# A change to a kernel

A Trainium2 kernel in raw Bass. Each change is traced through the code before it is run; then its result is given, and at the end why.

## The inputs

From the reference program:

~~~python
kernel_name = 'mk_adaln_d1_jaxref_r8_9651f8'
~~~

The reference program's inputs, by name, type and shape:

~~~text
L0_attn_x: float32 [16, 256, 128]
L0_attn_Wq: float32 [128, 128]
L0_attn_bq: float32 [128]
L0_attn_Wk: float32 [128, 128]
L0_attn_bk: float32 [128]
L0_attn_Wv: float32 [128, 128]
L0_attn_bv: float32 [128]
L0_attn_Wo: float32 [128, 128]
L0_attn_bo: float32 [128]
L0_attn_W1: float32 [128, 512]
L0_attn_b1: float32 [512]
L0_attn_W2: float32 [512, 128]
L0_attn_b2: float32 [128]
L0_attn_g1: float32 [128]
L0_attn_beta1: float32 [128]
L0_attn_g2: float32 [128]
L0_attn_beta2: float32 [128]
L0_ffn_W_r: float32 [128, 128]
L0_ffn_W_k: float32 [128, 128]
L0_ffn_W_v: float32 [128, 128]
L0_ffn_mu_r: float32 [128]
L0_ffn_mu_k: float32 [128]
L0_c: float32 [16, 128]
L0_wmod: float32 [128, 768]
~~~

## The kernel

This version passes the check below. Parts that the changes do not touch are left out, as marked.

~~~python
from contextlib import ExitStack
import numpy as np
import concourse.bass as bass
from concourse import mybir
F32 = mybir.dt.float32
BF16 = mybir.dt.bfloat16
ALU = mybir.AluOpType
ACT = mybir.ActivationFunctionType
S, L, D = 16, 256, 128
NC = L // 128
H, DH = 16, 8
FF = 4
# ... lines 13 to 19 stand in the diff
    with ExitStack() as ctx:
        def sb(name, shape, dt=F32):
            return ctx.enter_context(nc.sbuf_tensor(name, shape, dt))
        def sem(name):
            return ctx.enter_context(nc.semaphore(name))
        banks = [ctx.enter_context(nc.psum_tensor(f"bank{i}", [128, 512], F32)) for i in range(8)]
        wq, wk, wv, wo = (sb(n, [128, D]) for n in ("wq", "wk", "wv", "wo"))
        w1 = sb("w1", [128, FF * 128])
        w2 = sb("w2", [128, FF, D])
        wmod = sb("wmod", [128, 6 * D])
        mix_w = sb("mix_w", [128, 3, D])
        mix_wT = sb("mix_wT", [128, 3 * D])
# ... lines 32 to 46 stand in the diff
        gate_sign = sb("gate_sign", [S, 2, D])
        gate_pos = sb("gate_pos", [S, 2, D])
        gate_size = sb("gate_size", [S, 2, D])
        gates = sb("gates", [S, 2, D])
        mod_rows = sb("mod_rows", [S, 4, D])
# ... lines 52 to 60 left out
        x_all = sb("x_all", [128, S * NC, D])
        bv_row = [sb(f"bv_row{p}", [128, D]) for p in range(2)]
        gm_rows = [sb(f"gm_rows{p}", [128, 3, D]) for p in range(2)]
        n1 = [sb(f"n1_{p}", [128, NC, D]) for p in range(2)]
        hT = [sb(f"hT{p}", [128, L]) for p in range(2)]
        exp_k = sb("exp_k", [128, NC, D])
        k_sb = sb("k_sb", [128, NC, D])
        exp_q = sb("exp_q", [128, L])
        qT = sb("qT", [128, L])
        a_sb = sb("a_sb", [128, D + 1])
        wv_mod = sb("wv_mod", [128, D])
        ksum = a_sb[:, D:D + 1]
        kv_raw = sb("kv_raw", [128, D])
        kvs = sb("kvs", [128, D + H])
        den = sb("den", [128, NC, H])
        rden = sb("rden", [128, NC, H])
        att = sb("att", [128, NC, D])
        attT = sb("attT", [128, L])
        ny = sb("ny", [128, NC, D])
        x1T = sb("x1T", [128, L])
        hid = sb("hid", [128, FF, L])
        z1 = sb("z1", [128, NC, D])
# ... lines 83 to 92 stand in the diff
        wv_gate = sb("wv_gate", [128, D])
# ... lines 94 to 103 stand in the diff
        row_loaded, bias_loaded, rows_stored = map(sem, ("row_loaded", "bias_loaded", "rows_stored"))
        bv_in = [sem(f"bv_in{p}") for p in range(2)]
        gm_in = [sem(f"gm_in{p}") for p in range(2)]
# ... lines 107 to 125 stand in the diff
        out_dram = out.rearrange("s (c p) d -> s p c d", p=128)
        def chunked(bank):
            return bank[:, 0:NC * D].rearrange("p (c d) -> p c d", c=NC)
        def steps(eng, step):
            for t in range(STEPS_DEEP + 1):
                step(0, t)
            with eng.Fori(STEPS_DEEP // 2, S // 2 - 1) as j:
                for off in (1, 2):
# ... lines 134 to 139 stand in the diff
            if isinstance(count, int):
                count = min(count, most)
                if count <= 0:
                    return
            eng.wait_ge(signal, count)
        block = ctx.enter_context(nc.Block())
        @block.sync
        def _(sp):
            sp.dma_start(x_all[:, 0:NC, :], x_dram[:, 0:NC, :]).then_inc(x_in[0], 16)
# ... lines 149 to 151 left out
            sp.dma_start(x_all[:, NC:2 * NC, :], x_dram[:, NC:2 * NC, :]).then_inc(x_in[1], 16)
            sp.dma_start(wv[:, :], a["Wv"]).then_inc(wvo_loaded, 16)
            sp.dma_start(wo[:, :], a["Wo"]).then_inc(wvo_loaded, 16)
            sp.dma_start(x_all[:, 2 * NC:4 * NC, :], x_dram[:, 2 * NC:4 * NC, :]).then_inc(x_in[2], 16)
# ... lines 156 to 159 left out
            sp.dma_start(x_all[:, 4 * NC:, :], x_dram[:, 4 * NC:, :]).then_inc(x_in[3], 16)
            sp.wait_ge(dve_setup, 8)
            sp.dma_start(scratch, mod_rows[:, :, :]).then_inc(rows_stored, 16)
            sp.wait_ge(rows_stored, 16)
            def load_bv(j, off):
# ... lines 165 to 167 left out
                need(sp, kvr_ok, s - 1)
                sp.dma_start(bv_row[p][:, :], scratch[bass.ds(s, 1), BV_ROW, :].broadcast_to([128, D])).then_inc(bv_in[p], 16)
            def load_gm(j, off):
# ... lines 171 to 173 left out
                need(sp, wvg_ok, s - 1)
                sp.dma_start(gm_rows[p][:, :, :],
                             scratch[bass.ds(s, 1), G_ROW:, :].broadcast_to([128, 3, D])).then_inc(gm_in[p], 16)
            def store(j, off):
# ... lines 178 to 180 left out
                need(sp, out_ok, s + 1)
                sp.dma_start(out_dram[bass.ds(s, 1), :, :, :].squeeze(0), out_sb[:, :, :]).then_inc(stored, 16)
# ... lines 183 to 188 left out
            sp.wait_ge(stored, 16 * S)
        @block.scalar
        def _(act):
# ... lines 192 to 195 left out
            for i, name in enumerate(("bk", "bq", "bo", "b2")):
                act.dma_start(bias3[:, i, :], a[name].rearrange("(a d) -> a d", a=1).broadcast_to([3, D])).then_inc(bias_loaded, 16)
            for i, name in enumerate(("g2", "beta2", "bv")):
                act.dma_start(row_in[:, i, :], a[name].rearrange("(a d) -> a d", a=1).broadcast_to([S, D])).then_inc(row_loaded, 16)
            act.wait_ge(pe_setup, 1)
            nc.scalar.activation(tanh_c[:, :], banks[0][:, 0:S], ACT.Tanh, scale=0.5).then_inc(act_setup, 1)
            act.wait_ge(pe_setup, 2)
            nc.scalar.activation(vec_cols[:, :], banks[5][:, 0:8], ACT.Copy).then_inc(act_setup, 1)
            act.wait_ge(pe_setup, 6)
            nc.scalar.activation(mix_wT[:, :], banks[7][:, 0:3 * D], ACT.Copy).then_inc(act_setup, 1)
            act.wait_ge(act_setup, 2)
            def col(i):
# ... lines 208 to 234 stand in the diff
                        if f == 2:
                            need(act, w1b_mm, sd + 1)
                        last = nc.scalar.activation(hid[:, f, :], banks[7 if f < 2 else 6][:, (f % 2) * L:(f % 2 + 1) * L],
# ... lines 238 to 256 stand in the diff
            nc.gpsimd.memset(ident[:, :], 0.0).then_inc(const_pool, 1)
            nc.gpsimd.memset(headmask[:, :, :], 1.0).then_inc(const_pool, 1)
            pool.wait_ge(const_pool, 2)
            nc.gpsimd.affine_select(out=ident[:, :], in_=ident[:, :], compare_op=ALU.not_equal, fill=1.0, base=0,
                                    pattern=[[-1, 128]], channel_multiplier=1).then_inc(const_pool, 1)
            nc.gpsimd.affine_select(out=headmask[:, :, :], in_=headmask[:, :, :], compare_op=ALU.is_ge, fill=0.0,
                                    base=0, pattern=[[-DH, H], [0, DH]], channel_multiplier=1).then_inc(const_pool, 1)
            pool.wait_ge(const_pool, 4)
# ... lines 265 to 277 stand in the diff
                if live(j, off - 4):
                    need(pool, stored, 16 * se, 16 * S)
                    need(pool, prod_ok, se + 1)
                    nc.gpsimd.tensor_tensor(out_sb[:, :, :], x2[off % 2][:, :, :], prod[:, :, :],
# ... lines 282 to 298 stand in the diff
                    nc.gpsimd.tensor_tensor(xb[:, :, :], x_all[:, bass.ds(NC * sd, NC), :],
# ... lines 300 to 315 stand in the diff
        def _(dve):
# ... lines 317 to 348 stand in the diff
            dve.wait_ge(const_pool, 5)
            nc.vector.tensor_scalar(bias3[:, 0:2, :], bias3[:, 0:2, :], 1.0, None, ALU.add).then_inc(parts, 1)
            dve.wait_ge(parts, 1)
            nc.vector.tensor_copy(part_hi[:, :, :], bias3[:, :, :]).then_inc(parts, 1)
            dve.wait_ge(parts, 2)
            nc.vector.tensor_tensor(rest1[:, :, :], bias3[:, :, :], part_hi[:, :, :], ALU.subtract).then_inc(parts, 1)
            dve.wait_ge(parts, 3)
            nc.vector.tensor_copy(part_mid[:, :, :], rest1[:, :, :]).then_inc(parts, 1)
            dve.wait_ge(parts, 4)
            nc.vector.tensor_tensor(rest2[:, :, :], rest1[:, :, :], part_mid[:, :, :], ALU.subtract).then_inc(parts, 1)
            dve.wait_ge(parts, 5)
            nc.vector.tensor_copy(part_lo[:, :, :], rest2[:, :, :]).then_inc(parts, 1)
            nc.vector.tensor_scalar(pick1[:, :, :], part_hi[:, :, :], ident[0:3, 0:1], None, ALU.mult).then_inc(parts, 1)
            dve.wait_ge(parts, 7)
            nc.vector.scalar_tensor_tensor(pick2[:, :, :], part_mid[:, :, :], ident[0:3, 1:2], pick1[:, :, :], ALU.mult,
                                           ALU.add).then_inc(parts, 1)
            dve.wait_ge(parts, 8)
# ... lines 366 to 373 stand in the diff
                raw = banks[2][0:S, 0:2 * D].rearrange("p (k d) -> p k d", k=2)
                nc.vector.tensor_scalar(gate_sign[:, :, :], raw, 0.0, 2.0, ALU.is_ge, ALU.mult)
                nc.vector.tensor_scalar(gate_pos[:, :, :], raw, 0.25, None, ALU.max).then_inc(dve_setup, 1)
                dve.wait_ge(dve_setup, 4)
                nc.vector.scalar_tensor_tensor(gate_size[:, :, :], raw, -1.0, gate_pos[:, :, :], ALU.mult,
                                               ALU.max).then_inc(dve_setup, 1)
                dve.wait_ge(dve_setup, 5)
                nc.vector.scalar_tensor_tensor(gates[:, :, :], gate_sign[:, :, :], -1.0, gate_size[:, :, :], ALU.add,
                                               ALU.mult).then_inc(dve_setup, 1)
                dve.wait_ge(dve_setup, 6)
                nc.vector.tensor_tensor(mod_rows[:, G_ROW, :], gates[:, 0, :], row_in[:, 0, :], ALU.mult)
                nc.vector.tensor_tensor(mod_rows[:, GB_ROW, :], gates[:, 0, :], row_in[:, 1, :], ALU.mult)
# ... lines 386 to 486 stand in the diff
            pe.wait_ge(const_pool, 5)
            pe.wait_ge(c_loaded, 16)
            nc.tensor.transpose(banks[0][:, 0:S], c_in[:, :], ident[0:S, 0:S]).then_inc(pe_setup, 1)
            pe.wait_ge(vec_loaded, 80)
            nc.tensor.transpose(banks[5][:, 0:8], vec_rows[:, :], ident[0:8, 0:8]).then_inc(pe_setup, 1)
            pe.wait_ge(dve_setup, 2)
            pe.wait_ge(wmod_loaded, 16)
            for i, chunk in enumerate((1, 4, 0, 3)):
                last = nc.tensor.matmul(banks[1][:, i * S:(i + 1) * S], wmod[:, chunk * D:(chunk + 1) * D], siluT[:, :],
                                        start=True, stop=True)
            last.then_inc(pe_setup, 1)
            for i, chunk in enumerate((2, 5)):
                last = nc.tensor.matmul(banks[2][0:S, i * D:(i + 1) * D], siluT[:, :], wmod[:, chunk * D:(chunk + 1) * D],
                                        start=True, stop=True)
# ... lines 501 to 507 stand in the diff
            last.then_inc(pe_setup, 1)
            pe.wait_ge(kq_loaded, 32)
            pe.wait_ge(w1_loaded, 16)
            pe.wait_ge(w2_loaded, 16)
            pe.wait_ge(parts, 9)
            pe.wait_ge(act_setup, 3)
            wrT, wkT = mix_wT[:, 0:D], mix_wT[:, D:2 * D]
            def transpose_in(bank, tile, signal):
                for c in range(NC):
                    last = nc.tensor.transpose(bank[:, c * 128:(c + 1) * 128], tile[:, c, :], ident[:, :])
                last.then_inc(signal, 1)
            def bias_into(bank, i):
                nc.tensor.matmul(chunked(bank), ones3[:, 0:128], bias_parts[:, i:i + 1, :].broadcast_to([3, NC, D]),
                                 start=True, stop=False)
            def residual_into(bank, tileT, c):
                return nc.tensor.matmul(bank[:, c * D:(c + 1) * D], tileT[:, c * 128:(c + 1) * 128], ident[:, :],
                                        start=False, stop=False, is_transpose=RES_TRANSPOSE)
            def feed_forward_out(f0, f1):
                for f in range(f0, f1):
                    for c in range(NC):
                        last = nc.tensor.matmul(banks[6][:, c * D:(c + 1) * D], hid[:, f, c * 128:(c + 1) * 128], w2[:, f, :],
                                                start=False, stop=(f == FF - 1 and c == NC - 1))
                return last
            def step(j, off):
                t = 2 * j + off
                sa, sb_, sd, sc, se = t, t - 1, t - 2, t - 3, t - 4
                if live(j, off):
# ... lines 535 to 552 stand in the diff
                    need(pe, wvg_ok, se + 1)
                    need(pe, kvr_ok, se + 4)
                    for c in range(NC):
                        last = nc.tensor.matmul(banks[3][:, c * D:(c + 1) * D], ksqT[:, c * 128:(c + 1) * 128], wv_gate[:, :],
                                                start=True, stop=True)
                    last.then_inc(v_mm, 1)
                if live(j, off):
                    need(pe, hT_ok, sa + 1)
                    need(pe, k_ok, sa)
                    bias_into(banks[4], 0)
                    for c in range(NC):
                        last = nc.tensor.matmul(banks[4][:, c * D:(c + 1) * D], hT[off % 2][:, c * 128:(c + 1) * 128],
                                                wk[:, :], start=False, stop=(c == NC - 1))
                    last.then_inc(k_mm, 1)
                    need(pe, q_ok, sa)
                    need(pe, tanh_ok, sa - 3)
# ... lines 569 to 577 stand in the diff
                    need(pe, reluk_ok, sd - 1)
                    for f in range(2):
                        last = nc.tensor.matmul(banks[7][:, f * L:(f + 1) * L], w1[:, f * 128:(f + 1) * 128], x1T[:, :],
                                                start=True, stop=True)
                    last.then_inc(w1a_mm, 1)
                    need(pe, z1_ok, sd)
                    for f in range(2):
# ... lines 585 to 602 stand in the diff
                        need(pe, prod_ok, se + 1)
                    else:
                        need(pe, kvr_ok, sa)
                    for c in range(NC):
                        nc.tensor.matmul(banks[3][:, 0:D], n1[off % 2][:, c, :], k_sb[:, c, :], start=(c == 0),
                                         stop=(c == NC - 1))
                    for c in range(NC):
# ... lines 610 to 615 stand in the diff
                    for c in range(NC):
                        residual_into(banks[6], x1T, c)
                    feed_forward_out(0, 2)
                if live(j, off):
                    need(pe, a_ok, sa + 1)
                    need(pe, wvm_ok, sa + 1)
                    nc.tensor.matmul(banks[3][:, 0:D], a_sb[:, 0:D], wv_mod[:, :], start=True, stop=True).then_inc(kv_mm, 1)
                if live(j, off - 2):
# ... lines 624 to 636 stand in the diff
_INS = {f"L0_attn_{n}": n for n in _NAMES}
_INS |= {f"L0_ffn_{n}": n for n in ("W_r", "W_k", "W_v", "mu_r", "mu_k")}
_INS |= {"L0_c": "c", "L0_wmod": "wmod"}
def kernel(**inputs):
# ... lines 641 to 644 left out
    for name, short in _INS.items():
        arr = np.ascontiguousarray(inputs[name])
        arrays[f"in_{name}"] = arr
        aps[short] = nc.dram_tensor(f"in_{name}", arr.shape, mybir.dt.from_np(arr.dtype), kind="ExternalInput").ap()
    out = nc.dram_tensor("out", (S, L, D), F32, kind="ExternalOutput").ap()
    scratch = nc.dram_tensor("mod_rows_dram", (S, 4, D), F32, kind="Internal").ap()
# ... lines 651 to 653 left out
~~~

## The check

Each version is built for the chip and then run in the instruction-level simulator with its race detector on. The run must end, and the outputs must be finite and agree with the reference within bounds. A version can fail by a data race, a semaphore race, a deadlock, NaN or inf, wrong values, a read of memory that it has not written, or a refusal by the build. The simulator fills memory that was never written with NaN and refuses most reads of bytes that still belong to an earlier tile. The race detector takes semaphore waits and drains, with what follows from them, as order. Queue order serves between TensorE's matmuls and transposes, except in the row-tile case below; on another engine it does not order a compute instruction's write after an earlier compute instruction's read, whatever the distance. It also counts as data races, when nothing orders them, two engines on one PSUM bank and 32-partition quadrant, reads included; two matmuls from different row tiles of one tiling mode into one bank and quadrant; and two Pool instructions in which different Q7 cores both read or both write the same 16 partitions, the cores being counted from each operand's start partition. A wait on an engine's compute instruction covers its earlier compute instructions. Most reads of SBUF or PSUM bytes last written under another tensor's name are refused, padding included.

## Change 1, to the kernel above

~~~diff
--- before.py
+++ after.py
@@ -13,7 +13,7 @@
 EPS_ATTN = 1e-6
 EPS_LN = 1e-5
 STEPS_DEEP = 4
-CA, CB, SA, SB = range(4)
+CA, CB, SA, SB, MOVE, KEEP, FIRST, KINDS = 0, 1, 2, 3, 4, 6, 8, 10
 BV_ROW, G_ROW, GB_ROW, GATE_ROW = range(4)
 ROWS = ("bq", "g1", "beta1", "b1", "mu_r", "mu_k")
 def build(nc, a, out, scratch):
@@ -32,15 +32,15 @@
         ident = sb("ident", [128, 128])
         ones = sb("ones", [128, 1])
         headmask = sb("headmask", [128, H, DH])
-        power = sb("power", [128, NC])
-        eps = sb("eps", [128, NC])
+        power = sb("power", [128, 3 * NC])
+        eps = sb("eps", [128, 3 * NC])
         ones3 = sb("ones3", [3, L], BF16)
         neg1 = sb("neg1", [128, 1])
         c_in = sb("c_in", [S, D])
         tanh_c = sb("tanh_c", [128, S])
         silu2 = sb("silu2", [128, S])
         siluT = sb("siluT", [128, S])
-        modT = sb("modT", [128, 4 * S])
+        modT = sb("modT", [128, KINDS, S])
         vec_rows = sb("vec_rows", [8, 128])
         vec_cols = sb("vec_cols", [128, 8])
         row_in = sb("row_in", [S, 3, D])
@@ -83,10 +83,8 @@
         xb = sb("xb", [128, NC, D])
         x2 = [sb(f"x2_{p}", [128, NC, D]) for p in range(2)]
         n3 = sb("n3", [128, NC, D])
-        h2T = sb("h2T", [128, 1 + L])
-        diff = sb("diff", [128, L])
-        xrT = sb("xrT", [128, L])
-        xkT = sb("xkT", [128, L])
+        keepT = sb("keepT", [128, 2, L])
+        mixT = sb("mixT", [128, 2, L])
         tanh_r = sb("tanh_r", [128, NC, D])
         relu_k = sb("relu_k", [128, L])
         ksqT = sb("ksqT", [128, L])
@@ -94,10 +92,11 @@
         prod = sb("prod", [128, NC, D])
         out_sb = sb("out_sb", [128, NC, D])
         NORMS = ("n1", "ny", "z", "n3")
-        stats = {n: sb(f"stats_{n}", [128, NC, 6]) for n in NORMS}
-        mv = {n: sb(f"mv_{n}", [128, NC, 2]) for n in NORMS}
-        vare = {n: sb(f"vare_{n}", [128, NC]) for n in NORMS}
-        rstd = {n: sb(f"rstd_{n}", [128, NC]) for n in NORMS}
+        chunks = {"n1": S * NC, "ny": NC, "z": NC, "n3": NC}
+        stats = {n: sb(f"stats_{n}", [128, chunks[n], 6]) for n in NORMS}
+        mv = {n: sb(f"mv_{n}", [128, chunks[n], 2]) for n in NORMS}
+        vare = {n: sb(f"vare_{n}", [128, chunks[n]]) for n in NORMS}
+        rstd = {n: sb(f"rstd_{n}", [128, chunks[n]]) for n in NORMS}
         x_in = [sem(f"x_in{i}") for i in range(4)]
         c_loaded, wmod_loaded, vec_loaded, kq_loaded = map(sem, ("c_loaded", "wmod_loaded", "vec_loaded", "kq_loaded"))
         wvo_loaded, w1_loaded, w2_loaded, mix_loaded = map(sem, ("wvo_loaded", "w1_loaded", "w2_loaded", "mix_loaded"))
@@ -107,19 +106,19 @@
         stored = sem("stored")
         const_pool, const_dve = sem("const_pool"), sem("const_dve")
         pe_setup, act_setup, dve_setup = sem("pe_setup"), sem("act_setup"), sem("dve_setup")
-        parts = sem("parts")
+        parts, shift_cols = sem("parts"), sem("shift_cols")
         (hT_mm, u_mm, x1T_mm, v_mm, k_mm, q_mm, attT_mm, w1a_mm, w1b_mm, h2T_mm, y_mm, aks_mm, z_mm, r_mm,
          kk_mm, kv_mm) = map(sem, ("hT_mm u_mm x1T_mm v_mm k_mm q_mm attT_mm w1a_mm w1b_mm h2T_mm y_mm aks_mm "
                                    "z_mm r_mm kk_mm kv_mm").split())
-        (hT_ok, x1T_ok, expk_ok, expq_ok, attT_ok, hida_ok, hidb_ok, h2T_ok, a_ok, tanh_ok, reluk_ok) = map(
-            sem, "hT_ok x1T_ok expk_ok expq_ok attT_ok hida_ok hidb_ok h2T_ok a_ok tanh_ok reluk_ok".split())
-        (n1_ok, ny_ok, n3_ok, k_ok, q_ok, wvm_ok, kvr_ok, den_ok, rden_ok, att_ok, z1_ok, x2_ok, mix_ok,
-         prod_ok) = map(sem, ("n1_ok ny_ok n3_ok k_ok q_ok wvm_ok kvr_ok den_ok rden_ok att_ok z1_ok x2_ok mix_ok "
+        (hT_ok, x1T_ok, wvm_ok, expk_ok, expq_ok, attT_ok, hida_ok, hidb_ok, keep_ok, a_ok, tanh_ok, reluk_ok, ksq_ok) = map(
+            sem, ("hT_ok x1T_ok wvm_ok expk_ok expq_ok attT_ok hida_ok hidb_ok keep_ok a_ok tanh_ok reluk_ok "
+                 "ksq_ok").split())
+        (n1_ok, ny_ok, n3_ok, k_ok, q_ok, kvr_ok, den_ok, rden_ok, att_ok, z1_ok, x2_ok, mix_ok,
+         prod_ok) = map(sem, ("n1_ok ny_ok n3_ok k_ok q_ok kvr_ok den_ok rden_ok att_ok z1_ok x2_ok mix_ok "
                               "prod_ok").split())
         stats_ok = {n: sem(f"stats_ok_{n}") for n in NORMS}
         mv_ok = {n: sem(f"mv_ok_{n}") for n in NORMS}
-        s16_ok, kv_ok, xb_ok, diff_ok, ksq_ok, wvg_ok, out_ok = map(
-            sem, "s16_ok kv_ok xb_ok diff_ok ksq_ok wvg_ok out_ok".split())
+        s16_ok, kv_ok, xb_ok, wvg_ok, out_ok = map(sem, "s16_ok kv_ok xb_ok wvg_ok out_ok".split())
         vare_ok = {n: sem(f"vare_ok_{n}") for n in NORMS}
         rstd_ok = {n: sem(f"rstd_ok_{n}") for n in NORMS}
         x_dram = a["x"].rearrange("s (c p) d -> p (s c) d", p=128)
@@ -134,6 +133,7 @@
                     step(j, off)
             for t in range(S - 1, S + STEPS_DEEP):
                 step(0, t)
+        batches = [(0, 1), (1, 4), (4, 7), (7, 10), (10, 13), (13, 16)]
         def live(j, off):
             return not isinstance(j, int) or 0 <= off < S
         def need(eng, signal, count, most=S):
@@ -208,27 +208,29 @@
                 return vec_cols[:, i:i + 1]
             g1_col, beta1_col = col(0), col(1)
             act.wait_ge(dve_setup, 3)
+            act.wait_ge(shift_cols, 2)
+            act.wait_ge(wvo_loaded, 32)
+            def mod_col(kind, s):
+                return modT[:, kind, bass.ds(s, 1)]
             def step(j, off):
                 t = 2 * j + off
                 sa, sb_, sd, sc = t, t - 1, t - 2, t - 3
                 if live(j, off):
                     need(act, y_mm, sa - 1)
+                    need(act, kv_mm, sa)
                     need(act, hT_mm, sa + 1)
-                    nc.scalar.activation(hT[off % 2][:, :], banks[0][:, 0:L], ACT.Identity,
-                                         scale=modT[:, bass.ds(CA * S + t, 1)],
-                                         bias=modT[:, bass.ds(SA * S + t, 1)]).then_inc(hT_ok, 1)
+                    nc.scalar.activation(hT[off % 2][:, :], banks[0][:, 0:L], ACT.Identity, scale=mod_col(CA, sa),
+                                         bias=mod_col(SA, sa)).then_inc(hT_ok, 1)
                 if live(j, off - 2):
                     need(act, x1T_mm, sd + 1)
                     nc.scalar.activation(x1T[:, :], banks[2][:, 0:L], ACT.Identity, scale=g1_col,
                                          bias=beta1_col).then_inc(x1T_ok, 1)
                 if live(j, off):
+                    nc.scalar.activation(wv_mod[:, :], wv[:, :], ACT.Copy, scale=mod_col(CA, sa)).then_inc(wvm_ok, 1)
                     need(act, k_mm, sa + 1)
                     nc.scalar.activation(exp_k[:, :, :], chunked(banks[4]), ACT.Exp, bias=neg1[:, :]).then_inc(expk_ok, 1)
                     need(act, q_mm, sa + 1)
                     nc.scalar.activation(exp_q[:, :], banks[5][:, 0:L], ACT.Exp, bias=neg1[:, :]).then_inc(expq_ok, 1)
-                if live(j, off - 1):
-                    need(act, attT_mm, sb_ + 1)
-                    nc.scalar.activation(attT[:, :], banks[0][:, 0:L], ACT.Copy).then_inc(attT_ok, 1)
                 if live(j, off - 2):
                     need(act, w1a_mm, sd + 1)
                     for f in range(FF):
@@ -238,19 +240,26 @@
                                                     ACT.Relu, bias=col(4 + f))
                         if f % 2:
                             last.then_inc(hidb_ok if f == 3 else hida_ok, 1)
-                if live(j, off - 3):
-                    need(act, h2T_mm, sc + 1)
-                    nc.scalar.activation(h2T[:, 1:1 + L], banks[2][:, 0:L], ACT.Identity,
-                                         scale=modT[:, bass.ds(CB * S + sc, 1)],
-                                         bias=modT[:, bass.ds(SB * S + sc, 1)]).then_inc(h2T_ok, 1)
+                if live(j, off - 1):
+                    need(act, attT_mm, sb_ + 1)
+                    nc.scalar.activation(attT[:, :], banks[0][:, 0:L], ACT.Copy).then_inc(attT_ok, 1)
                 if live(j, off):
                     need(act, aks_mm, sa + 1)
                     nc.scalar.activation(a_sb[:, :], banks[3][:, 0:D + 1], ACT.Copy).then_inc(a_ok, 1)
                 if live(j, off - 3):
+                    need(act, mix_ok, sc)
+                    need(act, h2T_mm, sc + 1)
+                    nc.scalar.activation(keepT[:, :, 0:1], modT[:, FIRST:FIRST + 2, bass.ds(sc, 1)], ACT.Copy)
+                    for i in range(2):
+                        last = nc.scalar.activation(keepT[:, i, 1:L], banks[2][:, 0:L - 1], ACT.Identity,
+                                                    scale=mod_col(KEEP + i, sc), bias=mod_col(SB, sc))
+                    last.then_inc(keep_ok, 1)
+                    need(act, kk_mm, sc + 1)
+                    nc.scalar.activation(relu_k[:, :], banks[7][:, 0:L], ACT.Relu).then_inc(reluk_ok, 1)
+                    need(act, reluk_ok, sc + 1)
+                    nc.scalar.activation(ksqT[:, :], relu_k[:, :], ACT.Square).then_inc(ksq_ok, 1)
                     need(act, r_mm, sc + 1)
                     nc.scalar.activation(tanh_r[:, :, :], chunked(banks[5]), ACT.Tanh, scale=0.5).then_inc(tanh_ok, 1)
-                    need(act, kk_mm, sc + 1)
-                    nc.scalar.activation(relu_k[:, :], banks[7][:, 0:L], ACT.Relu).then_inc(reluk_ok, 1)
             steps(act, step)
         @block.gpsimd
         def _(pool):
@@ -265,13 +274,19 @@
             nc.gpsimd.affine_select(out=headmask[:, :, :], in_=headmask[:, :, :], compare_op=ALU.is_ge, fill=0.0,
                                     base=DH - 1, pattern=[[DH, H], [0, DH]], channel_multiplier=-1).then_inc(const_pool, 1)
             pool.wait_ge(const_pool, 5)
-            pool.wait_ge(const_dve, 6)
-            def norm_scale(name, count):
+            pool.wait_ge(const_dve, 5)
+            def norm_scale(name, count, first=0, last=NC):
+                n = last - first
                 need(pool, mv_ok[name], count)
-                nc.gpsimd.tensor_tensor(vare[name][:, :], mv[name][:, :, 1], eps[:, :], ALU.add).then_inc(vare_ok[name], 1)
+                nc.gpsimd.tensor_tensor(vare[name][:, first:last], mv[name][:, first:last, 1], eps[:, 0:n],
+                                        ALU.add).then_inc(vare_ok[name], 1)
                 need(pool, vare_ok[name], count)
-                nc.gpsimd.tensor_tensor(rstd[name][:, :], vare[name][:, :], power[:, :], ALU.pow).then_inc(rstd_ok[name], 1)
-            norm_scale("n1", 1)
+                nc.gpsimd.tensor_tensor(rstd[name][:, first:last], vare[name][:, first:last], power[:, 0:n],
+                                        ALU.pow).then_inc(rstd_ok[name], 1)
+            def batch_scale(i):
+                norm_scale("n1", i + 1, NC * batches[i][0], NC * batches[i][1])
+            batch_scale(0)
+            batch_scale(1)
             def step(j, off):
                 t = 2 * j + off
                 sa, sb_, sd, sc, se = t, t - 1, t - 2, t - 3, t - 4
@@ -282,17 +297,6 @@
                                             ALU.add).then_inc(out_ok, 1)
                 if live(j, off - 3):
                     norm_scale("n3", sc + 1)
-                if live(j, off + 1):
-                    norm_scale("n1", sa + 2)
-                if live(j, off - 3):
-                    need(pool, h2T_ok, sc + 1)
-                    nc.gpsimd.tensor_tensor(diff[:, :], h2T[:, 1:1 + L], h2T[:, 0:L], ALU.subtract).then_inc(diff_ok, 1)
-                if live(j, off - 1):
-                    norm_scale("ny", sb_ + 1)
-                if live(j, off):
-                    need(pool, a_ok, sa + 1)
-                    nc.gpsimd.tensor_tensor(kvs[:, D:D + H], headmask[:, :, 0], ksum[:, 0:1].broadcast_to([128, H]),
-                                            ALU.mult).then_inc(s16_ok, 1)
                 if live(j, off - 2):
                     need(pool, x2_ok, sd)
                     need(pool, gm_in[off % 2], 16 * (j + (off - 2) // 2 + 1), 16 * S)
@@ -300,16 +304,23 @@
                                             gm_rows[off % 2][:, GB_ROW - 1:GB_ROW, :].broadcast_to([128, NC, D]),
                                             ALU.add).then_inc(xb_ok, 1)
                 if live(j, off):
+                    need(pool, a_ok, sa + 1)
+                    nc.gpsimd.tensor_tensor(kvs[:, D:D + H], headmask[:, :, 0], ksum.broadcast_to([128, H]),
+                                            ALU.mult).then_inc(s16_ok, 1)
+                if isinstance(j, int) and t < 4:
+                    batch_scale(2 + t)
+                if live(j, off - 1):
+                    norm_scale("ny", sb_ + 1)
+                if live(j, off - 3):
+                    need(pool, v_mm, sc)
+                    nc.gpsimd.tensor_tensor(wv_gate[:, :], mix_wT[:, 2 * D:3 * D], gm_rows[(off - 3) % 2][:, GATE_ROW - 1, :],
+                                            ALU.mult).then_inc(wvg_ok, 1)
+                if live(j, off):
                     need(pool, kvr_ok, sa + 1)
                     nc.gpsimd.tensor_tensor(kvs[:, 0:D], kv_raw[:, :], headmask[:, :, :].rearrange("p h d -> p (h d)"),
                                             ALU.mult).then_inc(kv_ok, 1)
                 if live(j, off - 2):
                     norm_scale("z", sd + 1)
-                if live(j, off - 3):
-                    need(pool, reluk_ok, sc + 1)
-                    nc.gpsimd.tensor_tensor(ksqT[:, :], relu_k[:, :], relu_k[:, :], ALU.mult).then_inc(ksq_ok, 1)
-                    nc.gpsimd.tensor_tensor(wv_gate[:, :], mix_wT[:, 2 * D:3 * D], gm_rows[(off - 3) % 2][:, GATE_ROW - 1, :],
-                                            ALU.mult).then_inc(wvg_ok, 1)
             pool.wait_ge(act_setup, 3)
             steps(pool, step)
         @block.vector
@@ -317,32 +328,39 @@
             nc.vector.memset(ones[:, :], 1.0).then_inc(const_dve, 1)
             nc.vector.memset(neg1[:, :], -1.0).then_inc(const_dve, 1)
             nc.vector.memset(ones3[:, :], 1.0).then_inc(const_dve, 1)
-            nc.vector.memset(h2T[:, 0:1], 0.0).then_inc(const_dve, 1)
             nc.vector.memset(eps[:, :], EPS_LN).then_inc(const_dve, 1)
             nc.vector.memset(power[:, :], -0.5).then_inc(const_dve, 1)
-            def norm_stats(name, source):
-                for c in range(NC):
-                    last = nc.vector.bn_stats(stats[name][:, c, :], source(c))
-                last.then_inc(stats_ok[name], 1)
-            def norm_mv(name):
-                for c in range(NC):
-                    last = nc.vector.bn_aggr(mv[name][:, c, :], stats[name][:, c, :])
-                last.then_inc(mv_ok[name], 1)
+            def norm_stats(name, source, first=0, last=NC):
+                for c in range(first, last):
+                    ins = nc.vector.bn_stats(stats[name][:, c, :], source(c))
+                ins.then_inc(stats_ok[name], 1)
+            def norm_mv(name, first=0, last=NC):
+                for c in range(first, last):
+                    ins = nc.vector.bn_aggr(mv[name][:, c, :], stats[name][:, c, :])
+                ins.then_inc(mv_ok[name], 1)
             def normalise(name, dest, source, count, signal):
                 need(dve, rstd_ok[name], count)
                 for c in range(NC):
                     last = nc.vector.tensor_scalar(dest[:, c, :], source(c), mv[name][:, c, 0:1], rstd[name][:, c:c + 1],
                                                    ALU.subtract, ALU.mult)
                 last.then_inc(signal, 1)
-            def x_chunk(j, off):
-                return lambda c: x_all[:, bass.ds(NC * (2 * j + off) + c, 1), :].squeeze(1)
+            def batch_stats(i):
+                first, last = NC * batches[i][0], NC * batches[i][1]
+                norm_stats("n1", lambda c: x_all[:, c, :], first, last)
+                dve.wait_ge(stats_ok["n1"], i + 1)
+                norm_mv("n1", first, last)
+            def normalise_x(j, off):
+                for c in range(NC):
+                    at = bass.ds(NC * (2 * j + off) + c, 1)
+                    last = nc.vector.tensor_scalar(n1[off % 2][:, c, :], x_all[:, at, :].squeeze(1),
+                                                   mv["n1"][:, at, 0], rstd["n1"][:, at], ALU.subtract, ALU.mult)
+                last.then_inc(n1_ok, 1)
             dve.wait_ge(x_in[0], 16)
-            norm_stats("n1", x_chunk(0, 0))
-            dve.wait_ge(stats_ok["n1"], 1)
-            norm_mv("n1")
+            batch_stats(0)
             dve.wait_ge(act_setup, 1)
             nc.vector.scalar_tensor_tensor(silu2[:, :], tanh_c[:, :], 1.0, banks[0][:, 0:S], ALU.add, ALU.mult).then_inc(dve_setup, 1)
-            normalise("n1", n1[0], x_chunk(0, 0), 1, n1_ok)
+            dve.wait_ge(rstd_ok["n1"], 1)
+            normalise_x(0, 0)
             dve.wait_ge(dve_setup, 1)
             nc.vector.tensor_scalar(siluT[:, :], silu2[:, :], 0.5, None, ALU.mult).then_inc(dve_setup, 1)
             dve.wait_ge(bias_loaded, 64)
@@ -366,8 +384,9 @@
             nc.vector.scalar_tensor_tensor(bias_parts[:, :, :], part_lo[:, :, :], ident[0:3, 2:3], pick2[:, :, :], ALU.mult,
                                            ALU.add).then_inc(parts, 1)
             dve.wait_ge(pe_setup, 3)
-            nc.vector.tensor_scalar(modT[:, 0:2 * S], banks[1][:, 0:2 * S], 1.0, None, ALU.add)
-            nc.vector.tensor_copy(modT[:, 2 * S:4 * S], banks[1][:, 2 * S:4 * S]).then_inc(dve_setup, 1)
+            raw_cols = banks[1][:, 0:4 * S].rearrange("p (k s) -> p k s", k=4)
+            nc.vector.tensor_scalar(modT[:, CA:CB + 1, :], raw_cols[:, CA:CB + 1, :], 1.0, None, ALU.add)
+            nc.vector.tensor_copy(modT[:, SA:SB + 1, :], raw_cols[:, SA:SB + 1, :]).then_inc(dve_setup, 1)
             def gate_rows():
                 dve.wait_ge(pe_setup, 4)
                 dve.wait_ge(row_loaded, 48)
@@ -386,101 +405,112 @@
                 nc.vector.tensor_scalar(mod_rows[:, GATE_ROW, :], gates[:, 1, :], 0.5, None, ALU.mult).then_inc(dve_setup, 1)
                 dve.wait_ge(pe_setup, 5)
                 nc.vector.tensor_tensor(mod_rows[:, BV_ROW, :], banks[3][0:S, 0:D], row_in[:, 2, :], ALU.add).then_inc(dve_setup, 1)
+            def shift_columns():
+                dve.wait_ge(act_setup, 2)
+                dve.wait_ge(dve_setup, 3)
+                for i in range(2):
+                    mu = vec_cols[:, 2 + i:3 + i]
+                    nc.vector.tensor_scalar(modT[:, FIRST + i, :], modT[:, SB, :], mu, None, ALU.mult)
+                    last = nc.vector.tensor_scalar(modT[:, MOVE + i, :], modT[:, CB, :], mu, None, ALU.mult)
+                last.then_inc(shift_cols, 1)
+                dve.wait_ge(shift_cols, 1)
+                nc.vector.tensor_tensor(modT[:, KEEP:KEEP + 2, :], modT[:, CB:CB + 1, :].broadcast_to([128, 2, S]),
+                                        modT[:, MOVE:MOVE + 2, :], ALU.subtract).then_inc(shift_cols, 1)
             gate_rows()
+            shift_columns()
+            dve.wait_ge(x_in[1], 16)
+            dve.wait_ge(x_in[2], 16)
+            batch_stats(1)
             def step(j, off):
                 t = 2 * j + off
-                sa, sb_, sd, sc, se = t, t - 1, t - 2, t - 3, t - 4
+                sa, sb_, sc, sd, se = t, t - 1, t - 3, t - 2, t - 4
                 u = banks[1][:, 0:NC * (D + H)].rearrange("p (c e) -> p c e", c=NC)
                 y = chunked(banks[1])
                 z = chunked(banks[6])
+                x2_c = x2[(off - 3) % 2]
                 if live(j, off - 3):
                     need(dve, rstd_ok["z"], sc + 1)
                     for c in range(NC):
                         last = nc.vector.scalar_tensor_tensor(z1[:, c, :], z[:, c, :], mv["z"][:, c, 0:1],
                                                               gm_rows[(off - 3) % 2][:, G_ROW - 1, :], ALU.subtract, ALU.mult)
                     last.then_inc(z1_ok, 1)
+                    need(dve, xb_ok, sc + 1)
+                    need(dve, out_ok, sc - 1)
+                    need(dve, z1_ok, sc + 1)
+                    for c in range(NC):
+                        last = nc.vector.scalar_tensor_tensor(x2_c[:, c, :], z1[:, c, :], rstd["z"][:, c:c + 1],
+                                                              xb[:, c, :], ALU.mult, ALU.add)
+                    last.then_inc(x2_ok, 1)
+                if live(j, off):
+                    need(dve, expk_ok, sa + 1)
+                    nc.vector.scalar_tensor_tensor(k_sb[:, :, :], exp_k[:, :, :], 1.0, chunked(banks[4]), ALU.min,
+                                                   ALU.max).then_inc(k_ok, 1)
+                if live(j, off - 3):
+                    need(dve, x2_ok, sc + 1)
+                    norm_stats("n3", lambda c: x2_c[:, c, :])
+                    need(dve, stats_ok["n3"], sc + 1)
                 if live(j, off - 1):
                     need(dve, u_mm, sb_ + 1)
                     nc.vector.tensor_scalar(den[:, :, :], u[:, :, D:D + H], EPS_ATTN, None, ALU.add).then_inc(den_ok, 1)
                 if live(j, off - 3):
-                    need(dve, z1_ok, sc + 1)
-                    need(dve, xb_ok, sc + 1)
-                    need(dve, out_ok, sc - 1)
-                    for c in range(NC):
-                        last = nc.vector.scalar_tensor_tensor(x2[(off - 3) % 2][:, c, :], z1[:, c, :], rstd["z"][:, c:c + 1],
-                                                              xb[:, c, :], ALU.mult, ALU.add)
-                    last.then_inc(x2_ok, 1)
+                    norm_mv("n3")
                 if live(j, off - 1):
                     need(dve, den_ok, sb_ + 1)
                     nc.vector.reciprocal(rden[:, :, :], den[:, :, :]).then_inc(rden_ok, 1)
+                if live(j, off):
+                    need(dve, expq_ok, sa + 1)
+                    nc.vector.scalar_tensor_tensor(qT[:, :], exp_q[:, :], 1.0, banks[5][:, 0:L], ALU.min,
+                                                   ALU.max).then_inc(q_ok, 1)
+                if live(j, off - 1):
                     need(dve, rden_ok, sb_ + 1)
                     for c in range(NC):
                         last = nc.vector.tensor_tensor(att[:, c, :].rearrange("p (h d) -> p h d", h=H),
                                                        u[:, c, 0:D].rearrange("p (h d) -> p h d", h=H),
                                                        rden[:, c, :].unsqueeze(2).broadcast_to([128, H, DH]), ALU.mult)
                     last.then_inc(att_ok, 1)
-                if live(j, off - 3):
-                    need(dve, x2_ok, sc + 1)
-                    norm_stats("n3", lambda c: x2[(off - 3) % 2][:, c, :])
-                    need(dve, stats_ok["n3"], sc + 1)
                 if live(j, off - 4):
                     need(dve, v_mm, se + 1)
                     need(dve, out_ok, se)
                     nc.vector.scalar_tensor_tensor(prod[:, :, :], tanh_r[:, :, :], 1.0, chunked(banks[3]), ALU.add,
                                                    ALU.mult).then_inc(prod_ok, 1)
                 if live(j, off - 3):
-                    norm_mv("n3")
-                if live(j, off + 1):
-                    if isinstance(j, int) and off < 4:
-                        dve.wait_ge(x_in[(1, 2, 2, 3)[off]], 16)
-                    norm_stats("n1", x_chunk(j, off + 1))
-                    need(dve, stats_ok["n1"], sa + 2)
-                if live(j, off):
-                    need(dve, expk_ok, sa + 1)
-                    nc.vector.scalar_tensor_tensor(k_sb[:, :, :], exp_k[:, :, :], 1.0, chunked(banks[4]), ALU.min,
-                                                   ALU.max).then_inc(k_ok, 1)
-                if live(j, off + 1):
-                    norm_mv("n1")
-                if live(j, off - 3):
                     need(dve, h2T_mm, sc)
-                    normalise("n3", n3, lambda c: x2[(off - 3) % 2][:, c, :], sc + 1, n3_ok)
-                if live(j, off):
-                    need(dve, expq_ok, sa + 1)
-                    nc.vector.scalar_tensor_tensor(qT[:, :], exp_q[:, :], 1.0, banks[5][:, 0:L], ALU.min,
-                                                   ALU.max).then_inc(q_ok, 1)
-                    need(dve, kv_mm, sa)
-                    nc.vector.tensor_scalar(wv_mod[:, :], wv[:, :], modT[:, bass.ds(CA * S + t, 1)], None,
-                                            ALU.mult).then_inc(wvm_ok, 1)
+                    normalise("n3", n3, lambda c: x2_c[:, c, :], sc + 1, n3_ok)
+                if isinstance(j, int) and t < 4:
+                    if t == 0:
+                        dve.wait_ge(x_in[3], 16)
+                    batch_stats(2 + t)
                 if live(j, off - 1):
                     need(dve, y_mm, sb_ + 1)
                     norm_stats("ny", lambda c: y[:, c, :])
                     need(dve, stats_ok["ny"], sb_ + 1)
                 if live(j, off + 1):
                     need(dve, aks_mm, sa)
-                    normalise("n1", n1[(off + 1) % 2], x_chunk(j, off + 1), sa + 2, n1_ok)
+                    if isinstance(j, int) and t < 5:
+                        dve.wait_ge(rstd_ok["n1"], (2, 2, 2, 3, 6)[t])
+                    normalise_x(j, off + 1)
                 if live(j, off - 1):
                     norm_mv("ny")
+                if live(j, off - 3):
+                    need(dve, keep_ok, sc + 1)
+                    for i in range(2):
+                        last = nc.vector.scalar_tensor_tensor(mixT[:, i, :], banks[2][:, 0:L], modT[:, MOVE + i, bass.ds(sc, 1)],
+                                                              keepT[:, i, :], ALU.mult, ALU.add)
+                    last.then_inc(mix_ok, 1)
                 if live(j, off - 1):
                     normalise("ny", ny, lambda c: y[:, c, :], sb_ + 1, ny_ok)
-                if live(j, off - 3):
-                    need(dve, diff_ok, sc + 1)
-                    nc.vector.scalar_tensor_tensor(xrT[:, :], diff[:, :], vec_cols[:, 2:3], h2T[:, 0:L], ALU.mult, ALU.add)
-                    nc.vector.scalar_tensor_tensor(xkT[:, :], diff[:, :], vec_cols[:, 3:4], h2T[:, 0:L], ALU.mult,
-                                                   ALU.add).then_inc(mix_ok, 1)
                 if live(j, off - 2):
                     need(dve, z_mm, sd + 1)
                     norm_stats("z", lambda c: z[:, c, :])
                     need(dve, stats_ok["z"], sd + 1)
                 if live(j, off):
-                    need(dve, kv_mm, sa + 1)
                     need(dve, a_ok, sa + 1)
                     need(dve, bv_in[off % 2], 16 * (j + off // 2 + 1), 16 * S)
-                    nc.vector.scalar_tensor_tensor(kv_raw[:, :], bv_row[off % 2][:, :], ksum[:, 0:1], banks[3][:, 0:D],
+                    need(dve, kv_mm, sa + 1)
+                    nc.vector.scalar_tensor_tensor(kv_raw[:, :], bv_row[off % 2][:, :], ksum, banks[3][:, 0:D],
                                                    ALU.mult, ALU.add).then_inc(kvr_ok, 1)
                 if live(j, off - 2):
                     norm_mv("z")
-            dve.wait_ge(act_setup, 2)
-            dve.wait_ge(wvo_loaded, 32)
             steps(dve, step)
         @block.tensor
         def _(pe):
@@ -501,7 +531,7 @@
             last.then_inc(pe_setup, 1)
             pe.wait_ge(dve_setup, 3)
             pe.wait_ge(wvo_loaded, 32)
-            nc.tensor.matmul(banks[3][0:S, 0:D], modT[:, SA * S:(SA + 1) * S], wv[:, :], start=True, stop=True).then_inc(pe_setup, 1)
+            nc.tensor.matmul(banks[3][0:S, 0:D], modT[:, SA, :], wv[:, :], start=True, stop=True).then_inc(pe_setup, 1)
             pe.wait_ge(mix_loaded, 48)
             for i in range(3):
                 last = nc.tensor.transpose(banks[7][:, i * D:(i + 1) * D], mix_w[:, i, :], ident[:, :])
@@ -535,18 +565,9 @@
                     need(pe, n1_ok, sa + 1)
                     need(pe, attT_ok, sa - 1)
                     transpose_in(banks[0], n1[off % 2], hT_mm)
-                if live(j, off - 1):
-                    need(pe, q_ok, sb_ + 1)
-                    need(pe, s16_ok, sb_ + 1)
-                    need(pe, kv_ok, sb_ + 1)
-                    need(pe, ny_ok, sb_)
-                    for c in range(NC):
-                        last = nc.tensor.matmul(banks[1][:, c * (D + H):(c + 1) * (D + H)], qT[:, c * 128:(c + 1) * 128],
-                                                kvs[:, :], start=True, stop=True)
-                    last.then_inc(u_mm, 1)
                 if live(j, off - 2):
                     need(pe, ny_ok, sd + 1)
-                    need(pe, h2T_ok, sd - 1)
+                    need(pe, mix_ok, sd - 1)
                     transpose_in(banks[2], ny, x1T_mm)
                 if live(j, off - 4):
                     need(pe, ksq_ok, se + 1)
@@ -569,9 +590,14 @@
                     nc.tensor.matmul(banks[5][:, 0:L], bias_parts[:, 1, :], ones3[:, :], start=True, stop=False)
                     nc.tensor.matmul(banks[5][:, 0:L], wq[:, :], hT[off % 2][:, :], start=False, stop=True).then_inc(q_mm, 1)
                 if live(j, off - 1):
-                    need(pe, att_ok, sb_ + 1)
-                    need(pe, hT_ok, sb_ + 2)
-                    transpose_in(banks[0], att, attT_mm)
+                    need(pe, s16_ok, sb_ + 1)
+                    need(pe, kv_ok, sb_ + 1)
+                    need(pe, q_ok, sb_ + 1)
+                    need(pe, ny_ok, sb_)
+                    for c in range(NC):
+                        last = nc.tensor.matmul(banks[1][:, c * (D + H):(c + 1) * (D + H)], qT[:, c * 128:(c + 1) * 128],
+                                                kvs[:, :], start=True, stop=True)
+                    last.then_inc(u_mm, 1)
                 if live(j, off - 2):
                     need(pe, x1T_ok, sd + 1)
                     need(pe, hida_ok, sd)
@@ -585,18 +611,10 @@
                         last = nc.tensor.matmul(banks[6][:, f * L:(f + 1) * L], w1[:, (2 + f) * 128:(3 + f) * 128],
                                                 x1T[:, :], start=True, stop=True)
                     last.then_inc(w1b_mm, 1)
-                if live(j, off - 3):
-                    need(pe, n3_ok, sc + 1)
-                    need(pe, x1T_ok, sc + 2)
-                    transpose_in(banks[2], n3, h2T_mm)
-                if live(j, off - 1):
-                    need(pe, attT_ok, sb_ + 1)
-                    bias_into(banks[1], 2)
-                    for c in range(NC):
-                        residual_into(banks[1], hT[(off - 1) % 2], c)
-                        last = nc.tensor.matmul(banks[1][:, c * D:(c + 1) * D], attT[:, c * 128:(c + 1) * 128], wo[:, :],
-                                                start=False, stop=(c == NC - 1))
-                    last.then_inc(y_mm, 1)
+                if live(j, off - 1):
+                    need(pe, att_ok, sb_ + 1)
+                    need(pe, hT_ok, sb_ + 2)
+                    transpose_in(banks[0], att, attT_mm)
                 if live(j, off):
                     need(pe, k_ok, sa + 1)
                     if live(j, off - 4):
@@ -610,6 +628,18 @@
                         last = nc.tensor.matmul(banks[3][:, D:D + 1], k_sb[:, c, :], ones[:, :], start=(c == 0),
                                                 stop=(c == NC - 1))
                     last.then_inc(aks_mm, 1)
+                if live(j, off - 1):
+                    need(pe, attT_ok, sb_ + 1)
+                    bias_into(banks[1], 2)
+                    for c in range(NC):
+                        residual_into(banks[1], hT[(off - 1) % 2], c)
+                        last = nc.tensor.matmul(banks[1][:, c * D:(c + 1) * D], attT[:, c * 128:(c + 1) * 128], wo[:, :],
+                                                start=False, stop=(c == NC - 1))
+                    last.then_inc(y_mm, 1)
+                if live(j, off - 3):
+                    need(pe, n3_ok, sc + 1)
+                    need(pe, x1T_ok, sc + 2)
+                    transpose_in(banks[2], n3, h2T_mm)
                 if live(j, off - 2):
                     need(pe, hidb_ok, sd + 1)
                     bias_into(banks[6], 3)
@@ -624,13 +654,13 @@
                     feed_forward_out(2, FF).then_inc(z_mm, 1)
                 if live(j, off - 3):
                     need(pe, mix_ok, sc + 1)
+                    need(pe, hida_ok, sc + 2)
+                    nc.tensor.matmul(banks[7][:, 0:L], wkT, mixT[:, 1, :], start=True, stop=True).then_inc(kk_mm, 1)
                     need(pe, q_ok, sc + 4)
                     for c in range(NC):
-                        last = nc.tensor.matmul(banks[5][:, c * D:(c + 1) * D], xrT[:, c * 128:(c + 1) * 128], wrT,
+                        last = nc.tensor.matmul(banks[5][:, c * D:(c + 1) * D], mixT[:, 0, c * 128:(c + 1) * 128], wrT,
                                                 start=True, stop=True)
                     last.then_inc(r_mm, 1)
-                    need(pe, hida_ok, sc + 2)
-                    nc.tensor.matmul(banks[7][:, 0:L], wkT, xkT[:, :], start=True, stop=True).then_inc(kk_mm, 1)
             steps(pe, step)
 RES_TRANSPOSE = True
 _NAMES = ("x", "Wq", "bq", "Wk", "bk", "Wv", "bv", "Wo", "bo", "W1", "b1", "W2", "b2", "g1", "beta1", "g2", "beta2")
~~~

### Trace

1. Hunks in order.
- Constants: `CA..KINDS` index a 3-D `modT`.
- Buffers: `power`, `eps` widen to 3*NC; `modT` becomes [128, 10, 16]; `h2T`, `diff`, `xrT`, `xkT` give way to `keepT`, `mixT`; n1 statistics cover S*NC chunks.
- Semaphores: `shift_cols`, `keep_ok` come; `h2T_ok`, `diff_ok` go; `batches` is added.
- ACT: `wv_mod` arrives, attT moves after hid, `keepT` replaces h2T, `Square` arrives, and `tanh_r` moves behind `relu_k` and `ksqT`.
- Pool: n1 scaling in batches, `diff` and `ksqT` gone, xb, s16 and wvg reordered, `const_dve` wait 5.
- DVE: `batch_stats`, `normalise_x`, `shift_columns`, new step order, mixing from banks[2].
- PE: u, attT, y, h2T, kk and r reordered; `mix_ok` guards banks[2].

2. Setup counts. DVE memsets are ones, neg1, ones3, eps, power: five, and `pool.wait_ge(const_dve, 5)` matches. `shift_columns` waits `act_setup` 2 (vec_cols) and `dve_setup` 3 (modT rows 0 to 3). The first `shift_cols` increment sits on the last MOVE write, and KEEP waits for it. ACT waits for 2, so FIRST, MOVE and KEEP are all written. Indices reach 9 of 10.

3. Arithmetic. Before: mu*cur + (1-mu)*prev with cur = CB*n + SB and 0 before column 0. Now column i is MOVE*n[i] + KEEP*n[i-1] + SB, and column 0 is MOVE*n[0] + mu*SB. KEEP = CB - MOVE, and `keepT[:, i, 1:L]` reads `banks[2][:, 0:L-1]`. The values agree.

4. Batched n1. Batch 1 covers samples 1 to 3, after x_in[1] and x_in[2]; batches 2 to 5 cover 4 to 15, after x_in[3] at t=0. `normalise_x` at t=0..4 needs samples 1, 2, 3, 4, 5, lying in batches 1, 1, 1, 2, 2, so counts 2, 2, 2, 3, 3; the tuple waits 2, 2, 2, 3, 6. Pool makes count 6 at t=3. The largest batch is 6 chunks, equal to the width of `eps`. The DVE read of mv is ordered through Pool, which waited `mv_ok`. Sound.

5. Does the later u_mm let DVE overwrite qT too early? At step t, PE issues q_mm(t) before u_mm(t-1), which still reads the one qT. DVE waits `need(dve, u_mm, sb_ + 1)` for den before writing qT in the same step. That line closes it.

6. banks[2]. x1T transposes wait `mix_ok` sd-1, which is the mix of step t-1. The h2T transposes wait `x1T_ok` sc+2. DVE reads only after `keep_ok`, so the ACT read is over. `keepT` is rewritten after `mix_ok` sc. `mixT` is rewritten after `keep_ok`, which ACT issues after its `r_mm` wait in the previous step. No conflict.

7. `wv_mod` on ACT: `kv_mm` sa covers the previous read, `wvo_loaded` 32 the source, and PE keeps `wvm_ok`. `relu_k` is rewritten after `kk_mm`, which PE issued after waiting for the previous `ksq_ok`, so the Square read is ordered. `wv_gate` waits `v_mm` sc. The gm_rows reload through `wvg_ok` still covers the DVE read, since Pool's n3 wait on `mv_ok` lies after z1.

8. `tanh_r`. DVE reads it in `prod` with only `need(dve, v_mm, se + 1)` and `need(dve, out_ok, se)` in front. There is no wait on `tanh_ok` in DVE. What ordered it before? ACT issued tanh, then `relu_k` with `reluk_ok`; Pool waited that for `ksqT`; PE waited `ksq_ok` for v_mm. A wait on `reluk_ok` covered the earlier tanh. After the change ACT issues `relu_k`, `ksqT` (`ksq_ok`), then waits `r_mm` and issues `tanh_r`. So `ksq_ok` and v_mm no longer cover it.

9. Does some other wait cover it? PE has `need(pe, tanh_ok, sa - 3)`, but after v_mm and only under `live(j, off)`. At a middle trip, t=8, DVE waits `expk_ok` 9 and `expq_ok` 9 before `prod`. ACT issued those in step 8, after the tanh of step 7 for sample 4. `prod` at t=8 reads sample 4, so those waits cover it. The same holds up to t=15.

10. The drain. At t=16 `live(j, off)` is false for off=16, so the expk and expq waits vanish. `prod` reads sample 12, whose tanh is the last ACT instruction of step 15. DVE waits in step 16 before `prod`:
- `rstd_ok["z"]` 14, from Pool's step 15, following DVE's own mv_ok;
- `xb_ok` 14 and `out_ok`, Pool work that waits on x2, gm and prod;
- `u_mm` 16, from PE after `s16_ok`, `kv_ok`, `q_ok`, `ny_ok`;
- `v_mm` 13, from PE after `ksq_ok` 13, `wvg_ok` 13, `kvr_ok` 16.

Of these, the ACT instructions reached are at latest the Square of step 15 and its predecessors. PE's step 16 wait for `x1T_ok` comes after u_mm. DVE's step 15 tail waits (`keep_ok`, `z_mm`, `a_ok`, `kv_mm`) also precede the tanh. No chain reaches it.

11. Last trip, t=19: only the `live(off-4)` parts remain. DVE waits `v_mm` 16, which follows `ksq_ok` 16, and `out_ok` 15. The tanh of sample 15 follows that Square on ACT and merely waits `r_mm`. Nothing orders its write with the DVE read. t=17 and 18 have the same shape: the z and x2 waits reach ACT's hid work of the previous step at most, before its tanh.

12. Could a hang come first? Middle step: DVE z1, x2, k; PE u; DVE att, prod; Pool out, n3 scale; DVE n3; PE attT, aks; ACT attT, a; PE y, h2T; ACT keep; DVE mix; PE kk, r; ACT tanh. Pool's ny scaling needs `a_ok` and `mv_ok`, both available by then. Each wait looks to earlier work, and no cycle appears.

13. Weighing. Layouts, counts and values close. The missing order between ACT's `tanh_r` write and DVE's `prod` read at t=16 to 19 holds on every schedule as the race detector counts order, whether or not the values come out right. The forecast is a data race on `tanh_r`, in the drain steps.

Verdict before the run: it fails with a data race (chance of passing: 4 in 100).

### Result

The version failed with a data race.

~~~text
RaceCondition: Single-core race (core 0)
READ(tanh_r) without proper synchronization with prior op WRITE(tanh_r) which is Activation instruction #259, but this READ is only synchronized with Activation instructions through #258.
Prior Instruction I-475 : ACT Activation wait:S[r_mm]>=13 out=[dt.float32@tanh_r_set:[[256, 128], [1, 256]]] in=[dt.float32@bank5_set:[[512, 128], [1, 256]], 0, 0.5, 0] func=ActivationFunctionType.Tanh  update:S[tanh_ok]++1
Current Instruction I-1430 : DVE TensorScalarPtr wait:S[out_ok]>=12 out=[dt.float32@prod_set:[[256, 128], [1, 256]]] in=[dt.float32@tanh_r_set:[[256, 128], [1, 256]], 1, dt.float32@bank3_set:[[512, 128], [1, 256]]] op0=AluOpType.add reverse0=False op1=AluOpType.mult reverse1=False apply_transpose=False is_tensor_scalar_addr=False is_scalar_tensor_tensor=True is_tensor_tensor_scan=False negate_second_output=False  update:S[prod_ok]++1
~~~

## Trying a fix

Steps 8 and 10 found this. `r_mm` 13 and `out_ok` 12 identify sample 12: its tanh is Activation #259, while the `prod` read at t=16 is ordered only through #258, the Square behind `ksq_ok` 13. DVE needs a direct wait on `tanh_ok` before `prod`.

~~~diff
--- before.py
+++ after.py
@@ -471,4 +471,5 @@
                 if live(j, off - 4):
                     need(dve, v_mm, se + 1)
+                    need(dve, tanh_ok, se + 1)
                     need(dve, out_ok, se)
                     nc.vector.scalar_tensor_tensor(prod[:, :, :], tanh_r[:, :, :], 1.0, chunked(banks[3]), ALU.add,
~~~

`tanh_ok` reaches `se + 1` with the tanh that `prod` reads, in the middle trips and at t=16 to 19 alike. That tanh belongs to ACT's previous step and needs `r_mm` of that step, whose DVE work is already issued, so no wait cycle forms. The next tanh still follows `prod` through `mix_ok` and `r_mm`. The bank 5, `mixT` and `ksqT` reuses stay ordered in the drain. The remaining risk is a second fault that this race hid. Chance of passing: 90 in 100.

The patched version passed the check.

The run confirms that the wait on `tanh_ok` cures the fault and that no second fault was hidden from the check; the patched version was not run on a chip. From t=4 to 15 the exp waits already gave this order, so the new wait adds order only in the drain, where the data needs it. It gives up no part of the change and no overlap that was safe. The try says that DVE needs a direct wait; what the read needs is order after the tanh, and a chain of waits that reaches the tanh or a later ACT compute instruction would also give it.

## Why change 1 failed

By the check's rule a wait on an engine's compute instruction covers its earlier compute instructions, not its later ones. Before the change the tanh stood ahead of `relu_k`, so Pool's `need(pool, reluk_ok, sc + 1)` covered it and carried that order through `ksq_ok` to `v_mm`. A chip can be harmed too: the Trainium skill's architecture page says that engines synchronize only through semaphores and calls unsynced access a real hazard, so `prod` could use the previous sample's tanh (not run).

The trace in hindsight. Steps 8 to 10 decided it, and they hold: the lost cover through `ksq_ok`, the accidental cover by the exp waits up to t=15, and the first failure at t=16 on sample 12. The same fault at t=17 to 19, claimed in step 11, follows from the code but was not seen in a run, as the message names one pair only. One detail of step 11 is false: at t=17 and 18 the z wait reaches past the hid work, to the `keepT` writes of ACT's previous step, because DVE waits `keep_ok` before it issues the z `mv_ok` that Pool waits for. Those writes still precede the tanh, so the conclusion of step 11 stands. The patched version, which differs by the single wait, settles for the simulator that steps 2 to 7 and 12 hid no second failure.

To carry over. When a change moves a compute instruction behind the one whose semaphore used to cover it, look at each reader for a wait that reaches the moved instruction or a later compute instruction of its engine, directly or through other engines, and trace the drain steps, where waits under `live(j, off)` that covered it by accident drop out.
